# A change to a kernel

A Trainium2 kernel in raw Bass. Each change is traced through the code before it is run; then its result is given, and at the end why.

## The inputs

The reference program's inputs, by name, type and shape:

~~~text
x: float32 [16, 128, 1024]
ctx_4096: float32 [16, 128, 1024]
g_xattn: float32 [1]
g_ffn: float32 [1]
L0_xattn_Wq: float32 [1024, 1024]
L0_xattn_Wk: float32 [1024, 256]
L0_xattn_Wv: float32 [1024, 256]
L0_xattn_Wo: float32 [1024, 1024]
L0_ffn_W_gate: float32 [2752, 1024]
L0_ffn_W_up: float32 [2752, 1024]
L0_ffn_W_down: float32 [1024, 2752]
~~~

## The kernel

This version passes the check below. Parts that the changes do not touch are left out, as marked.

~~~python
from contextlib import ExitStack
import concourse.bass as bass
from concourse import mybir
P = 128
BATCH, SEQ, D = 16, 128, 1024
HEADS, KV_HEADS, HD = 32, 8, 32
GQ = HEADS // KV_HEADS
F = 2752
EPS = 1e-5
SCALE = float(HD) ** -0.5
TOK = 512
NB = TOK // SEQ
NG = BATCH // NB
K8 = D // P
HALF = 512
NH = D // HALF
NQ = D // P
NKV = 2 * KV_HEADS * HD // P
NC = NQ + NKV
CS = 4
NO = D // P
RS = 4
UNITS = NB * NH * GQ
PAIRS = UNITS // 2
H2 = P // 2
YN = NB * NH
# ... lines 27 to 33 stand in the diff
FR = F % P
FT = QUADS + 1
PROD = 7
PRODS = PROD * QUADS + 4
SPLITS = PROD * QUADS + 2
COMBS = 5 * QUADS + 1
TRIPS = 9
RING = 3
FIRST = (0, 3, 6)
TILES = (3, 3, 2)
PASSES = len(TILES)
# ... lines 45 to 59 left out
def gated_cross_attention_ffn(nc, x, ctx_t, wc, wr, wf, wm, wd, g_xattn, g_ffn, x1d, hd, out):
    with ExitStack() as ctx:
# ... lines 62 to 75 left out
        x1 = at("x1", [P, NB, D], F32, o_x1)
        pt_h = at("pt_h", [P, 2, 4, 2 * P], F32R, o_x1)
        pt_l = at("pt_l", [P, 2, 4, 2 * P], F32R, o_x1 + 8192)
        kc_h = at("kc_h", [P, 2, TOK], F32R, o_kc)
        kc_l = at("kc_l", [P, 2, TOK], F32R, o_kc + 4096)
# ... lines 81 to 83 left out
        xn = at("xn", [P, 2, D], F32, o_pb)
# ... lines 85 to 92 left out
        kb_h = at("kb_h", [P, NB, HALF], F32R, o_kb)
        kb_l = at("kb_l", [P, NB, HALF], F32R, o_kb + 8192)
# ... lines 95 to 97 left out
        vp_h = at("vp_h", [P, 2, 4, P], F32R, o_vp)
        vp_l = at("vp_l", [P, 2, 4, P], F32R, o_vp + 4096)
# ... lines 100 to 153 left out
        def sem(name):
            return ctx.enter_context(nc.semaphore(name))
# ... lines 156 to 167 left out
        x1_out = sem("x1_out")
# ... lines 169 to 175 left out
        v_hi, v_lo = sem("v_hi"), sem("v_lo")
        k_hi, k_lo = sem("k_hi"), sem("k_lo")
        xt1_hi, xt1_lo = sem("xt1_hi"), sem("xt1_lo")
        wc_used = sem("wc_used")
        o_first = sem("o_first")
        o_done = sem("o_done")
        s_done = sem("s_done")
        pt_done = sem("pt_done")
        pv_done = sem("pv_done")
        kv_done = sem("kv_done")
        kt_done = sem("kt_done")
        xt1_done = sem("xt1_done")
# ... lines 188 to 194 stand in the diff
        inverted = sem("inverted")
        normed = sem("normed")
        k_nat = sem("k_nat")
        x1_add = sem("x1_add")
        st1, st2 = sem("st1"), sem("st2")
        mv1_ready, mv2_ready = sem("mv1_ready"), sem("mv2_ready")
        mvx_ready = sem("mvx_ready")
        ve_ready = sem("ve_ready")
        rs1, rs2 = sem("rs1"), sem("rs2")
        xn1_ready = sem("xn1_ready")
        xa_in, xb_in = sem("xa_in"), sem("xb_in")
# ... lines 206 to 262 left out
        def _(sp):
            def load_wc(g, i):
                sp.wait_ge(wc_lo, wcn(g, i) - 1)
                sp.dma_start(wc_raw[:, i % 2, :], wc[i]).then_inc(wc_in[i % 2], 16)
            def load_wr(g, i):
                if i > 0:
                    sp.wait_ge(wr_lo, g * NO + (i if i != 7 else 5))
                sp.dma_start(wr_raw[:, :], wr[i]).then_inc(wr_in, 16)
            def load_ct(G, b, src):
                if b >= 2:
                    sp.wait_ge(ct_lo, G * NB + (b - 1))
# ... lines 274 to 283 stand in the diff
                load_wc(g, 6)
                load_wr(g, 1)
                load_wc(g, 7)
# ... lines 287 to 294 stand in the diff
                    sp.dma_start(xa[:, :, :], x1d[0:NB].rearrange("t p n -> p t n")).then_inc(xa_in, 16)
                    sp.dma_start(xb[:, :, :], x1d[NB:2 * NB].rearrange("t p n -> p t n")).then_inc(xb_in, 16)
                    load_fraw(0, 0, 0)
                sp.wait_ge(pt_done, g * UNITS + UNITS)
                for i in (5, 6):
                    sp.dma_start(wo_raw[:, i - 5, :], wr[i]).then_inc(wo_in[i - 5], 16)
                if not last:
                    load_xn(g, 0)
                    load_xn(g, 1)
                    load_wc(g, 10)
                    load_wc(g, 11)
                sp.wait_ge(pv_done, g * PAIRS + PAIRS)
                if not last:
                    for b in range(2):
                        load_ct(g + 1, b, ctx_t[bass.ds(g * NB + (NB + b), 1), :, :].rearrange("o p n -> (o p) n"))
                load_wr(g, 7)
                src = x[g * NB:(g + 1) * NB] if last else x[bass.ds(g * NB, NB), :, :]
                sp.dma_start(x1[:, :, :], src.rearrange("t p n -> p t n")).then_inc(x1_in, 16)
# ... lines 313 to 327 stand in the diff
                    sp.wait_ge(xp_done, 28 * s + 21)
                elif c == 1 and s == 0:
                    sp.wait_ge(xp_done, 16)
                elif c == 1:
                    sp.wait_ge(y_done, y_count(s, 0, 0))
                elif c > 1:
                    sp.wait_ge(w_lo, splits(s, c - 2, i, PROD))
                if c == QUADS:
                    sp.dma_start(fraw[par][:, 0, :], wm[:, :]).then_inc(fraw_in[par], 16)
                else:
                    src = wf[c] if isinstance(i, int) else wf[bass.ds(i * 2 + c, 1), :, :].rearrange("o p n -> (o p) n")
                    sp.dma_start(fraw[par][:, :, :].rearrange("p a n -> p (a n)"), src).then_inc(fraw_in[par], 16)
# ... lines 340 to 346 left out
            def store_h(s, c, i):
# ... lines 348 to 350 left out
                else:
                    dst = hd[s][c] if isinstance(i, int) else hd[s][bass.ds(i * 2 + c, 1), :, :].rearrange("o p n -> (o p) n")
                    sp.dma_start(dst, hb[:, :, :].rearrange("p a n -> p (a n)")).then_inc(h_out, 16)
            def load_down(s, p, f, i):
                n = step(s, p, f)
                k = n % RING
                cols = slice(FIRST[p] * P, (FIRST[p] + TILES[p]) * P)
                wide = slice(0, TILES[p] * P)
                if p == 0 and f == 0:
                    sp.wait_ge(h_out, 16 * (FT * s + 2 * RING) + 1)
                elif p == 0 and f == 2 * RING:
# ... lines 362 to 366 left out
                if f == FT - 1:
                    sp.dma_start(hr[k][0:FR, wide], hd[s][f, 0:FR, cols]).then_inc(bh_in[k], 16)
                    sp.dma_start(hr[k][FR:2 * FR, wide], hd[s][f, 0:FR, cols]).then_inc(bm_in, 16)
                    sp.dma_start(dr[k][:, :], wd[f]).then_inc(bw_in[k], 16)
                elif isinstance(i, int):
                    sp.dma_start(hr[k][:, wide], hd[s][f, :, cols]).then_inc(bh_in[k], 16)
                    sp.dma_start(dr[k][:, :], wd[f]).then_inc(bw_in[k], 16)
                else:
                    sp.dma_start(hr[k][:, wide], hd[s][bass.ds(i * 3 + f, 1), :, cols].rearrange("o p n -> (o p) n")
                                 ).then_inc(bh_in[k], 16)
                    sp.dma_start(dr[k][:, :], wd[bass.ds(i * 3 + f, 1), :, :].rearrange("o p n -> (o p) n")
# ... lines 378 to 398 left out
            def down(s):
                more = s + 1 < NS
                if more:
                    sp.wait_ge(x1_out, 16 * (BATCH - 1) + 1)
# ... lines 403 to 433 left out
            sp.sem_inc(x1_out, 1)
            sp.sem_inc(h_out, 1)
            for h in range(2):
                cols = slice(h * HALF, (h + 1) * HALF)
                sp.dma_start(ct_raw[:, 0, cols], ctx_t[0, :, cols]).then_inc(ct_in[0] if h else ct_first, 16)
                for i in range(NKV):
                    sp.dma_start(kv_raw[:, i, cols], wc[NQ + i, :, cols]).then_inc(kv_in[i][h], 16)
            sp.dma_start(gates[:, 0:1], bass.AP(g_xattn.tensor, 0, [[0, P], [1, 1]])).then_inc(gates_in, 16)
            sp.dma_start(gates[:, 1:2], bass.AP(g_ffn.tensor, 0, [[0, P], [1, 1]])).then_inc(gates_in, 16)
            load_ct(0, 1, ctx_t[1])
            sp.dma_start(x1[:, :, :], x[0:NB].rearrange("t p n -> p t n")).then_inc(first_in, 16)
# ... lines 445 to 448 left out
            for i in (2, 3):
                load_wc(0, i)
# ... lines 451 to 459 left out
        def _(pool):
            nc.gpsimd.memset(mhalf[:, :], -0.5)
            nc.gpsimd.memset(ident[:, :], 0.0).then_inc(ident_zero, 1)
            pool.wait_ge(ident_zero, 1)
            nc.gpsimd.affine_select(out=ident[:, :], in_=ident[:, :], compare_op=ALU.not_equal, fill=1.0,
                                    base=0, pattern=[[-1, P]], channel_multiplier=1).then_inc(consts, 1)
            pool.wait_ge(consts, 1)
            def rsqrt1(G, t, calls):
                pool.wait_ge(mv1_ready, G * NB + (t + 1))
                pool.sem_inc(passed, 1)
                nc.gpsimd.tensor_scalar(ve[:, t:t + 1], mv[:, t, 1:2], EPS, None, ALU.add).then_inc(ve_ready, 1)
                pool.wait_ge(ve_ready, calls)
                nc.gpsimd.tensor_tensor(rstd[:, t:t + 1], ve[:, t:t + 1], mhalf[:, :], ALU.pow).then_inc(rs1, 1)
# ... lines 473 to 482 stand in the diff
                    r = bass.AP(rinv, (n % 4) * 4, [[16, P], [1, 4], [0, P]])
                    nc.gpsimd.tensor_tensor(p, p, r, ALU.mult).then_inc(normed, 1)
                if not last:
                    for t in range(NB):
                        rsqrt1(g + 1, t, g * NB + (NB + t + 1))
            def rsqrt2(s):
                own = slice(8 * s, 8 * s + 8)
                pool.wait_ge(mv2_ready, 8 * s + 8)
                nc.gpsimd.tensor_scalar(ve2[:, own], mv2[:, own, 1], EPS, None, ALU.add).then_inc(ve_ready, 1)
                pool.wait_ge(ve_ready, BATCH + s + 1)
                nc.gpsimd.tensor_tensor(rstd2[:, own], ve2[:, own], bass.AP(mhalf, 0, [[1, P], [0, 8]]),
# ... lines 494 to 521 left out
            def weight_sums(s, c, i):
# ... lines 523 to 526 left out
                elif s > 0:
# ... lines 528 to 572 left out
        def _(act):
            def copy(out, in_, scale=1.0):
                return nc.scalar.activation(out, in_, ACT.Copy, scale=scale)
            def split_wc(g, i):
                act.wait_ge(wc_in[i % 2], wc_arrived(g, i))
                copy(column_slot(i)[0], wc_raw[:, i % 2, :].rearrange("p (k m) -> p k m", k=K8)).then_inc(wc_hi, 1)
# ... lines 579 to 596 left out
            def kt_out(G, b):
                act.wait_ge(kt_done, G * NB + (b + 1))
                copy(kc_h[:, :, b * P:(b + 1) * P],
                     ps[:, 2 + b % 2, 0:2 * P].rearrange("p (a m) -> p a m", a=2)).then_inc(k_hi, 1)
            def xt_out(G, t):
                for h in range(2):
                    act.wait_ge(xt1_done, G * 8 + (2 * t + h + 1))
                    copy(xt_h[:, 4 * h:4 * h + 4, t * P:(t + 1) * P],
                         ps[:, 4 + 2 * (t % 2) + h, :].rearrange("p (k m) -> p k m", k=4)).then_inc(xt1_hi, 1)
            def q_out(g, i):
                act.wait_ge(wc_used, g * NQ + (i + 1))
                copy(qo_h[0:H2, i, :], ps[0:H2, q_bank(i), :], SCALE)
                copy(qo_l[H2:P, i, :], ps[H2:P, q_bank(i), :], SCALE).then_inc(q_hi, 1)
            def pt_out(g, n):
                m, gi = n // 2, n % 2
                act.wait_ge(pt_done, g * UNITS + (n + 1))
                if m >= 2:
                    act.wait_ge(pv_done, g * PAIRS + (m - 1))
                copy(pt_h[:, m % 2, :, gi * P:(gi + 1) * P],
                     ps[:, 3 + n % 2, :].rearrange("p (j q) -> p j q", j=4)).then_inc(pt_hi, 1)
            def exps(g, n):
                act.wait_ge(maxed, g * UNITS + (n + 1))
                if n >= 4:
                    act.wait_ge(pt_done, g * UNITS + (n - 3))
                for j in range(4):
                    ins = nc.scalar.activation(pb[:, n % 4, j * P:(j + 1) * P], ps[:, n % 3, j * P:(j + 1) * P],
                                               ACT.Exp, bias=nmx[:, n % 4, j:j + 1],
                                               accum_out=sums[:, n % 4, j:j + 1])
                ins.then_inc(exped, 1)
            def o_out(g, m):
                k, b = m // NB, m % NB
                act.wait_ge(pv_done, g * PAIRS + (m + 1))
# ... lines 629 to 634 stand in the diff
                act.wait_ge(x1_out, g * (16 * NB) + 1)
                for n in range(STEPS + 1):
                    if n >= 7 and n % 2 == 1:
                        o_out(g, (n - 7) // 2)
                    if 3 <= n < UNITS + 3:
                        pt_out(g, n - 3)
                    if n < UNITS:
                        exps(g, n)
                    if n % 4 == 2 and n < UNITS - 8:
                        q_out(g, n // 4 + 2)
                    for i in COL_STEP:
                        if COL_STEP[i] == n and not (last and i >= NQ):
                            split_wc(g, i)
                    for i in ROW_STEP:
                        if ROW_STEP[i] == n:
                            split_wr(g, i)
                for e in range(4):
                    act.wait_ge(o_first, g * 4 + (e + 1))
                    split_wr(g, 4 + e)
                if not last:
                    G = g + 1
                    split_wc(g, NQ + 2)
                    split_wc(g, NQ + 3)
                    split_ct(G, 0)
# ... lines 659 to 678 stand in the diff
                par = c % 2
                if c > 0:
                    act.wait_ge(p_done, prods(s, c - 1, i, j + 1))
                elif s == 0 and j in (0, 1):
                    act.wait_ge(pt_done, NG * UNITS)
                elif s == 0 and j in (2, 3):
                    act.wait_ge(wr_lo, (NG - 1) * NO + 7)
                elif s == 0:
                    act.wait_ge(xp_done, 12)
                    act.wait_ge(ts_ready, 16)
                elif j == 1:
                    act.wait_ge(b_lo, 2 * STEPS_B * s)
                elif j in (2, 3):
                    act.wait_ge(xp_done, 28 * s + 28)
                elif j > 3:
# ... lines 694 to 698 left out
                elif j in (4, 5):
# ... lines 700 to 737 left out
            def first_quad():
# ... lines 739 to 748 left out
                act.wait_ge(x1_out, 16 * (BATCH - 1) + 1)
# ... lines 750 to 772 left out
            def down_hi(s, p, f, i):
                n = step(s, p, f)
                k = n % RING
                wide = slice(0, TILES[p] * P)
                if f >= RING:
                    act.wait_ge(f_done, i * 3 + stepped(s, p, f - RING))
                elif p > 0 and f == RING - 1:
                    act.wait_ge(y_done, y_count(s, p, 0))
                elif p > 0:
                    act.wait_ge(f_done, stepped(s, p - 1, FT + f - RING))
                elif f == 1:
                    act.wait_ge(p_done, prods(s, QUADS - 1, 0, PROD))
                elif f == 2:
# ... lines 786 to 795 left out
            for h in range(2):
                ks, cols = slice(4 * h, 4 * h + 4), slice(h * HALF, (h + 1) * HALF)
                act.wait_ge(ct_in[0] if h else ct_first, 16)
                copy(ct_h[:, 0, ks, :], ct_raw[:, 0, cols].rearrange("p (k m) -> p k m", k=4)
                     ).then_inc(ct_hi if h else first_hi, 1)
                for i in range(NKV):
                    act.wait_ge(kv_in[i][h], 16)
                    copy(wc_h[:, i, ks, :], kv_raw[:, i, cols].rearrange("p (k m) -> p k m", k=4)
# ... lines 804 to 809 left out
            kv_out(0, 1)
            split_ct(0, 3)
            kt_out(0, 0)
            xt_out(0, 0)
            kv_out(0, 2)
            kt_out(0, 1)
            xt_out(0, 1)
            split_wc(0, 0)
            xt_out(0, 2)
            xt_out(0, 3)
# ... lines 820 to 826 stand in the diff
                body(g, False)
            body(NG - 1, True)
            weight_hi(0, 0, 0, 0)
            first_tokens_hi(range(0, 4))
            weight_hi(0, 0, 0, 1)
            weight_hi(0, 0, 0, 2)
            first_tokens_hi(range(4, 6))
            weight_hi(0, 0, 0, 3)
            first_tokens_hi(range(6, 8))
            for s in range(NS):
                more = s + 1 < NS
# ... lines 838 to 867 left out
        def _(dve):
            def minus(out, whole, hi):
                return nc.vector.tensor_tensor(out, whole, hi.bitcast(F32), ALU.subtract)
            def split_wc(g, i):
                dve.wait_ge(wc_hi, wcn(g, i) + 1)
                hi, lo = column_slot(i)
                minus(lo, wc_raw[:, i % 2, :].rearrange("p (k m) -> p k m", k=K8), hi).then_inc(wc_lo, 1)
# ... lines 875 to 882 left out
            def v_out(G, b):
                dve.wait_ge(v_hi, G * NB + (b + 1))
                minus(vc_l[:, b, :], ps[:, b % 2, 2 * P:4 * P], vc_h[:, b, :]).then_inc(v_lo, 1)
            def k_out(G, b):
                dve.wait_ge(k_hi, G * NB + (b + 1))
                minus(kc_l[:, :, b * P:(b + 1) * P], ps[:, 2 + b % 2, 0:2 * P].rearrange("p (a m) -> p a m", a=2),
                      kc_h[:, :, b * P:(b + 1) * P]).then_inc(k_lo, 1)
            def xt_out(G, t):
                for h in range(2):
                    dve.wait_ge(xt1_hi, G * 8 + (2 * t + h + 1))
                    where = (slice(None), slice(4 * h, 4 * h + 4), slice(t * P, (t + 1) * P))
                    minus(xt_l[where], ps[:, 4 + 2 * (t % 2) + h, :].rearrange("p (k m) -> p k m", k=4),
                          xt_h[where]).then_inc(xt1_lo, 1)
            def q_out(g, i):
                dve.wait_ge(q_hi, g * NQ + (i + 1))
                for q, rows, others in ((qo_h, slice(0, H2), slice(H2, P)), (qo_l, slice(H2, P), slice(0, H2))):
# ... lines 899 to 914 stand in the diff
                    dst = bass.AP(vp, (m % 2) * 4 * P, [[8 * P, P], [P + HD, 4], [1, HD]])
                    ins = nc.vector.tensor_copy(dst, vc[:, b, a * P:(a + 1) * P].rearrange("p (j d) -> p j d", j=4).bitcast(F32))
                ins.then_inc(vp_built, 1)
            def row_max(g, n):
                dve.wait_ge(s_done, g * UNITS + (n + 1))
                nc.vector.tensor_reduce(nmx[:, n % 4, :], ps[:, n % 3, :].rearrange("p (j k) -> p j k", j=4),
                                        AX_X, ALU.max, negate=True).then_inc(maxed, 1)
            def invert(g, n):
                dve.wait_ge(exped, g * UNITS + (n + 1))
                nc.vector.reciprocal(rinv[:, n % 4, :], sums[:, n % 4, :]).then_inc(inverted, 1)
            def pt_out(g, n):
                m, gi = n // 2, n % 2
                dve.wait_ge(pt_hi, g * UNITS + (n + 1))
                where = (slice(None), m % 2, slice(None), slice(gi * P, (gi + 1) * P))
                minus(pt_l[where], ps[:, 3 + n % 2, :].rearrange("p (j q) -> p j q", j=4), pt_h[where]).then_inc(pt_lo, 1)
            def o_out(g, m):
                k, b = m // NB, m % NB
                dve.wait_ge(o_hi, g * PAIRS + (m + 1))
                where = (slice(None), slice(2 * k, 2 * k + 2), slice(b * P, (b + 1) * P))
                minus(qo_l[where], ps[:, 5, 0:2 * P].rearrange("p (g q) -> p g q", g=2), qo_h[where]).then_inc(o_lo, 1)
            def stats1(G, t, src):
                for h in range(2):
                    ins = nc.vector.bn_stats(st[:, t % 2, 6 * h:6 * h + 6], src[:, h * HALF:(h + 1) * HALF])
                ins.then_inc(st1, 1)
                dve.wait_ge(st1, G * NB + (t + 1))
                dve.sem_inc(passed, 1)
                nc.vector.bn_aggr(mv[:, t, :], st[:, t % 2, :]).then_inc(mv1_ready, 1)
            def normalise1(G, t, src):
# ... lines 943 to 951 stand in the diff
                    place = x1[:, t, d * HALF:(d + 1) * HALF]
                    nc.vector.scalar_tensor_tensor(place, ps[:, 2 * t + d, :], tg[:, 0:1], place,
                                                   ALU.mult, ALU.add).then_inc(x1_add, 1)
                dve.wait_ge(x1_add, g * YN + (2 * n + 2))
                for h in range(2):
                    ins = nc.vector.bn_stats(st[:, t % 2, 6 * h:6 * h + 6], x1[:, t, h * HALF:(h + 1) * HALF])
                ins.then_inc(st2, 1)
                dve.wait_ge(st2, g * NB + (n + 1))
                dve.sem_inc(passed, 1)
                nc.vector.bn_aggr(mvx[:, t, :], st[:, t % 2, :]).then_inc(mvx_ready, 1)
                where = mv2[:, g * NB + t, :] if isinstance(g, int) else mv2[:, bass.ds(g * NB + t, 1), :].rearrange("p o n -> p (o n)")
# ... lines 963 to 973 stand in the diff
                q_out(g, 0)
                q_out(g, 1)
                for n in range(STEPS + 1):
                    if n < UNITS:
                        row_max(g, n)
                    if 1 <= n < UNITS + 1:
                        invert(g, n - 1)
                    if n % 4 == 3 and n < UNITS - 8:
                        q_out(g, n // 4 + 2)
                    for i in COL_STEP:
                        if COL_STEP[i] + 1 == n and not (last and i >= NQ):
                            split_wc(g, i)
                    for i in ROW_STEP:
                        if ROW_STEP[i] + 1 == n:
                            split_wr(g, i)
                    if n >= 7 and n % 2 == 1:
                        m = (n - 7) // 2
                        o_out(g, m)
                        if m + 2 < PAIRS:
# ... lines 993 to 1002 stand in the diff
                    dve.wait_ge(xb_in, 16)
                    for t in range(NB):
                        for h, where in enumerate((xa[:, t, :], xb[:, t, :])):
                            b = 4 * h + t
                            nc.vector.tensor_scalar(where, where, mv2[:, b, 0:1], rstd2[:, b:b + 1],
                                                    ALU.subtract, ALU.mult).then_inc(xs_ready, 1)
                for e in range(4):
                    split_wr(g, 4 + e)
                if not last:
                    G = g + 1
                    split_wc(g, NQ + 2)
                    split_wc(g, NQ + 3)
                    split_ct(G, 0)
# ... lines 1016 to 1048 stand in the diff
                dve.wait_ge(rs2, s + 1)
                dve.wait_ge(xs_in[t % 2], 32 * (t // 2 + 1))
                for h in range(2):
                    b = 8 * s + 4 * h + t
                    where = xs[t % 2][:, h, :]
                    nc.vector.tensor_scalar(where, where, mv2[:, b, 0:1], rstd2[:, b:b + 1],
                                            ALU.subtract, ALU.mult).then_inc(xs_ready, 1)
            def first_tokens_lo(ns):
                for n in ns:
                    dve.wait_ge(xp_hi, n + 1)
                    minus(xop_l[n // 4][:, n % 4, :], ps[:, 6 + n % 2, :], xop_h[n // 4][:, n % 4, :]).then_inc(xp_lo, 1)
# ... lines 1060 to 1115 left out
            def first_quad():
                first_tokens_lo(range(8, 12))
                add_attention(NG - 1, LAST_ORDER[3], 3)
# ... lines 1119 to 1141 left out
            def down_lo(s, p, f, i):
                n = step(s, p, f)
                k = n % RING
                wide = slice(0, TILES[p] * P)
# ... lines 1146 to 1165 left out
            for h in range(2):
                ks, cols = slice(4 * h, 4 * h + 4), slice(h * HALF, (h + 1) * HALF)
                dve.wait_ge(ct_hi if h else first_hi, 1)
                minus(ct_l[:, 0, ks, :], ct_raw[:, 0, cols].rearrange("p (k m) -> p k m", k=4),
                      ct_h[:, 0, ks, :]).then_inc(ct_lo if h else first_lo, 1)
                for i in range(NKV):
                    dve.wait_ge(wc_hi if h else first_hi, i + (1 if h else 2))
                    minus(wc_l[:, i, ks, :], kv_raw[:, i, cols].rearrange("p (k m) -> p k m", k=4),
# ... lines 1174 to 1177 left out
            stats1(0, 0, x1[:, 0, :])
            stats1(0, 1, x1[:, 1, :])
            normalise1(0, 0, x1[:, 0, :])
            v_out(0, 0)
            split_ct(0, 2)
            stats1(0, 2, x1[:, 2, :])
            normalise1(0, 1, x1[:, 1, :])
            v_out(0, 1)
            split_ct(0, 3)
            stats1(0, 3, x1[:, 3, :])
            normalise1(0, 2, x1[:, 2, :])
            k_out(0, 0)
            xt_out(0, 0)
            normalise1(0, 3, x1[:, 3, :])
            v_out(0, 2)
            k_out(0, 1)
            xt_out(0, 1)
            split_wc(0, 0)
            xt_out(0, 2)
            xt_out(0, 3)
# ... lines 1198 to 1204 stand in the diff
                body(g, False)
            body(NG - 1, True)
            add_attention(NG - 1, LAST_ORDER[0], 0)
            first_tokens_lo(range(0, 4))
            add_attention(NG - 1, LAST_ORDER[1], 1)
            for j in range(3):
                weight_lo(0, 0, 0, j)
            first_tokens_lo(range(4, 6))
            weight_lo(0, 0, 0, 3)
            first_tokens_lo(range(6, 8))
            add_attention(NG - 1, LAST_ORDER[2], 2)
# ... lines 1216 to 1254 left out
        def _(pe):
            def three(out, w_hi_, w_lo_, m_h, m_l, first, last, goes_on=False):
                pe.matmul(out, w_hi_, m_h, start=first, stop=False, skip_group_check=goes_on)
                pe.matmul(out, w_hi_, m_l, start=False, stop=False, skip_group_check=goes_on)
                return pe.matmul(out, w_lo_, m_h, start=False, stop=last, skip_group_check=goes_on)
# ... lines 1260 to 1264 left out
                return ins
            def q_tile(g, i, ks):
                if ks[0] == 0:
                    pe.wait_ge(wc_lo, wcn(g, i) + 1)
                    if i >= 4:
                        pe.wait_ge(q_lo, g * NQ + (i - 1))
                ins = column_tile(ps[:, q_bank(i), :], i, ks)
                if ks[-1] == K8 - 1:
                    ins.then_inc(wc_used, 1)
            def scores(g, n):
# ... lines 1275 to 1281 stand in the diff
                for q, cols in ((qo_h, slice(0, 2 * P)), (qo_l, slice(2 * P, 4 * P))):
                    pe.matmul(ps[:, n % 3, cols], q[:, iq, toks], kb_h[:, b, cols], start=True, stop=False)
                    ins = pe.matmul(ps[:, n % 3, cols], q[:, iq, toks], kb_l[:, b, cols], start=False, stop=True)
                ins.then_inc(s_done, 1)
            def transpose_p(g, n):
                pe.wait_ge(normed, g * UNITS + (n + 1))
                if n >= 2:
                    pe.wait_ge(pt_lo, g * UNITS + (n - 1))
                for j in range(4):
                    ins = pe.transpose(ps[:, 3 + n % 2, j * P:(j + 1) * P], pb[:, n % 4, j * P:(j + 1) * P], ident[:, :])
                ins.then_inc(pt_done, 1)
            def weigh_values(g, m):
                pe.wait_ge(pt_lo, g * UNITS + (2 * m + 2))
# ... lines 1295 to 1297 left out
                for j in range(4):
                    ins = three(ps[:, 5, 0:2 * P], vp_h[:, m % 2, j, :], vp_l[:, m % 2, j, :],
                                pt_h[:, m % 2, j, :], pt_l[:, m % 2, j, :], j == 0, j == 3)
                ins.then_inc(pv_done, 1)
            def o_part(e, t, d):
                toks, cols = slice(t * P, (t + 1) * P), slice(d * HALF, (d + 1) * HALF)
                return three(ps[:, 2 * t + d, :], qo_h[:, e, toks], qo_l[:, e, toks],
                             wr_h[:, e % RS, cols], wr_l[:, e % RS, cols], e == 0, e == NO - 1)
            def kv(G, b, ks=range(K8)):
                if ks[-1] == K8 - 1:
                    pe.wait_ge(ct_lo, G * NB + (b + 1))
                if b >= 2:
                    pe.wait_ge(v_lo, G * NB + (b - 1))
# ... lines 1311 to 1316 left out
            def kt(G, b):
                pe.wait_ge(k_nat, G * NB + (b + 1))
                if b >= 2:
                    pe.wait_ge(k_lo, G * NB + (b - 1))
                for a in range(2):
                    ins = pe.transpose(ps[:, 2 + b % 2, a * P:(a + 1) * P], kn[:, b % 2, a * P:(a + 1) * P], ident[:, :])
                ins.then_inc(kt_done, 1)
            def xt1(G, t, src):
                pe.wait_ge(xn1_ready, G * NB + (t + 1))
                for h in range(2):
                    if t >= 2:
                        pe.wait_ge(xt1_lo, G * 8 + (2 * (t - 2) + h + 1))
                    for c in range(4):
                        k = 4 * h + c
                        ins = pe.transpose(ps[:, 4 + 2 * (t % 2) + h, c * P:(c + 1) * P],
                                           src[:, k * P:(k + 1) * P], ident[:, :])
                    ins.then_inc(xt1_done, 1)
            def body(g, last):
# ... lines 1335 to 1340 stand in the diff
                q_part(0)
                q_part(1)
                for n in range(STEPS):
                    if n < UNITS - 10:
                        q_part(n + 2)
                    if n < UNITS:
                        scores(g, n)
                    if 3 <= n < UNITS + 3:
                        transpose_p(g, n - 3)
                    w = n - (UNITS - 10)
                    if 0 <= w < 4 * NH:
# ... lines 1352 to 1359 left out
                    if n > UNITS:
                        if n == UNITS + 1:
                            pe.wait_ge(exped, g * UNITS + UNITS)
                        for w in (2 * (n - UNITS - 1), 2 * (n - UNITS - 1) + 1):
# ... lines 1364 to 1374 left out
                if last:
# ... lines 1376 to 1386 left out
                for t in range(0 if last else NB):
# ... lines 1388 to 1393 left out
                if not last:
                    G = g + 1
                    pe.wait_ge(wc_lo, wcn(g, NQ + 3) + 1)
                    pe.wait_ge(x1_add, g * YN + 2)
                    kv(G, 0)
                    kv(G, 1)
                    pe.wait_ge(x1_add, g * YN + 4)
                    kt(G, 0)
                    pe.wait_ge(x1_add, g * YN + 6)
                    xt1(G, 0, xn[:, 0, :])
                    pe.wait_ge(x1_add, g * YN + 8)
# ... lines 1405 to 1415 stand in the diff
                    pe.wait_ge(x1_add, (NG - 1) * YN + 2)
                else:
                    pe.wait_ge(xp_lo, n - 1)
                if j == 0:
                    pe.wait_ge(xs_ready, 8)
                elif j in (1, 2):
                    pe.wait_ge(ts_ready, 8)
                elif j == 4:
                    pe.wait_ge(ts_ready, 12)
                elif j == 6:
                    pe.wait_ge(ts_ready, 16)
                src, o = ((xa, 0), (t2, 0), (t1, 0), (xa, HALF), (xb, 0), (xb, HALF), (t4, 0))[j]
                for t in range(NB):
                    ins = pe.transpose(ps[:, 6 + n % 2, t * P:(t + 1) * P], src[:, t, o + k * P:o + (k + 1) * P], ident[:, :])
                ins.then_inc(xp_done, 1)
            def pair_tokens(s, t, j):
                n = 28 * s + PROD * t + j
                v = xs[t % 2]
                src = (v[:, 0, 0:HALF], ts[:, 1, :], ts[:, 0, :], v[:, 0, HALF:D], v[:, 1, 0:HALF], v[:, 1, HALF:D], ts[:, 2, :])
# ... lines 1435 to 1437 left out
                for k in range(KH):
                    ins = pe.transpose(ps[:, 6 + n % 2, k * P:(k + 1) * P], src[j][:, k * P:(k + 1) * P], ident[:, :])
                ins.then_inc(xp_done, 1)
            def product(s, c, i, n, jw, jx, bank, first, last, tokens=None):
                pe.wait_ge(w_lo, splits(s, c, i, (jw if c < QUADS else jw // 3) + 1))
                for k in range(KH):
                    ins = three(ps[:, bank, :], w_h[jw][:, k, :], w_l[jw][:, k, :], xop_h[jx][:, k, :], xop_l[jx][:, k, :],
                                first and k == 0, last and k == KH - 1, not first)
# ... lines 1446 to 1449 left out
            def quad(s, c, i):
# ... lines 1451 to 1455 left out
                elif s > 0:
# ... lines 1457 to 1500 left out
            def down_step(s, p, f, i, tokens=None):
# ... lines 1502 to 1504 left out
                for idx in range(NH * TILES[p]):
                    toks, cols = slice(idx // NH * P, (idx // NH + 1) * P), slice(idx % NH * HALF, (idx % NH + 1) * HALF)
# ... lines 1507 to 1509 left out
                    elif f == 0 and idx == 0:
                        pe.wait_ge(comb, combs(s, QUADS, 0, 0))
                        pe.wait_ge(silu, twos(s, QUADS, 0, 0))
                    elif f == 0 and idx == 4:
                        pe.wait_ge(silu, twos(s, QUADS, 0, 1))
                    elif f == 0 and idx == 5:
                        pe.wait_ge(comb, combs(s, QUADS, 0, 1))
                    if f == FT - 1:
                        pe.matmul(bank, hh[k][:, toks], dh[k][:, cols], start=False, stop=False)
                        ins = pe.matmul(bank, hh[k][:, toks], dl[k][:, cols], start=False, stop=True)
                        ins.then_inc(y_done, 1)
                    else:
                        ins = three(bank, hh[k][:, toks], hl[k][:, toks], dh[k][:, cols], dl[k][:, cols],
# ... lines 1523 to 1528 left out
            pe.wait_ge(first_lo, 1 + NKV)
            kv(0, 0, range(4))
            pe.wait_ge(wc_lo, NKV)
            kv(0, 0, range(4, K8))
            kv(0, 1)
            kt(0, 0)
            xt1(0, 0, x1[:, 0, :])
            kv(0, 2)
            kt(0, 1)
            xt1(0, 1, x1[:, 1, :])
            xt1(0, 2, x1[:, 2, :])
# ... lines 1540 to 1546 stand in the diff
            for s in range(NS):
                more = s + 1 < NS
                if s == 0:
                    first_quad()
                else:
                    quad(s, 0, 0)
                    pe.wait_ge(y_free, y_count(s, 0, 0))
                with pe.Fori(0, TRIPS) as i:
                    for c in (1, 2):
                        quad(s, c, i)
                quad(s, QUADS - 2, 0)
                quad(s, QUADS - 1, 0)
                mixed(s)
                for p in range(PASSES):
                    for f in range(RING):
# ... lines 1562 to 1564 left out
                        elif more and p == 1 and f == 1:
# ... lines 1566 to 1570 left out
                    for f in range(9, 12):
# ... lines 1572 to 1574 left out
                        elif more and f == 10:
# ... lines 1576 to 1581 left out
def kernel(x, ctx_4096, g_xattn, g_ffn, L0_xattn_Wq, L0_xattn_Wk, L0_xattn_Wv, L0_xattn_Wo,
# ... lines 1583 to 1589 left out
    def heads(w):
        return w.reshape(D, 2, 4, GQ, HD).transpose(0, 1, 3, 2, 4).reshape(D, D)
# ... lines 1592 to 1614 left out
~~~

## The check

Each version is built for the chip and then run in the instruction-level simulator with its race detector on. The run must end, and the outputs must be finite and agree with the reference within bounds. A version can fail by a data race, a semaphore race, a deadlock, NaN or inf, wrong values, a read of memory that it has not written, or a refusal by the build. The simulator fills memory that was never written with NaN and refuses most reads of bytes that still belong to an earlier tile.

## Change 1, to the kernel above

~~~diff
--- before.py
+++ after.py
@@ -27,7 +27,7 @@
 STEPS = UNITS + 5
 COL_STEP = {5: 0, 6: 5, 7: 9, 8: 32, 9: 33}
 ROW_STEP = {0: 1, 1: 13, 2: 17, 3: 21}
-KB_STEPS = (12, 13, 17, 20)
+KB_DMAS = 12 * 16
 NS = 2
 KH = K8 // 2
 QUADS = F // P
@@ -188,7 +188,8 @@
         passed = sem("passed")
         tg_ready = sem("tg_ready")
         kb_zero = sem("kb_zero")
-        kb_built = sem("kb_built")
+        vp_zero = sem("vp_zero")
+        kb_in = [sem(f"kb_in{b}") for b in range(NB)]
         vp_built = sem("vp_built")
         maxed = sem("maxed")
         exped = sem("exped")
@@ -274,10 +275,28 @@
                 sp.dma_start(ct_raw[:, b % 2, :], src).then_inc(ct_in[b % 2], 16)
             def load_xn(g, t):
                 if t >= 2:
-                    sp.wait_ge(xt1_done, g * 8 + (8 + 2 * (t - 2) + 2))
-                sp.dma_start(xn[:, t % 2, :], x[bass.ds(g * NB + (NB + t), 1), :, :].rearrange("o p n -> (o p) n")
+                    sp.sem_inc(passed, 1)
+                    sp.wait_ge(x1_out, g * (16 * NB) + 16 * (t - 1) + 1)
+                    sp.sem_inc(passed, 1)
+                sp.dma_start(xn[:, t, :] if t < 2 else x1[:, t - 2, :], x[bass.ds(g * NB + (NB + t), 1), :, :].rearrange("o p n -> (o p) n")
                              ).then_inc(xn_in[t % 2], 16)
+            def place_keys(g, a, b):
+                if a == 0:
+                    sp.wait_ge(kb_zero, g + 1)
+                    sp.sem_inc(passed, 1)
+                    sp.wait_ge(k_lo, g * NB + (b + 1))
+                else:
+                    sp.wait_ge(s_done, g * UNITS + (8 + 2 * b + 2))
+                keys = slice(b * P, (b + 1) * P)
+                for j in range(4):
+                    src, cols = slice(j * HD, (j + 1) * HD), slice(j * P, (j + 1) * P)
+                    sp.dma_start(kb_l[src, b, cols].bitcast(F32), kc_l[src, a, keys].bitcast(F32)).then_inc(kb_in[b], 16)
+                    for half in range(2):
+                        rows = slice(half * H2 + j % 2 * HD, half * H2 + j % 2 * HD + HD)
+                        sp.dma_start(kb_h[rows, b, cols].bitcast(F32), kc_h[src, a, keys].bitcast(F32)).then_inc(kb_in[b], 16)
             def body(g, last):
+                for b in range(NB):
+                    place_keys(g, 0, b)
                 load_wc(g, 4)
                 load_wr(g, 0)
                 load_wc(g, 5)
@@ -287,8 +306,13 @@
                 if not last:
                     load_wc(g, 8)
                     load_wc(g, 9)
-                for i in (2, 3, 4):
-                    load_wr(g, i)
+                place_keys(g, 1, 0)
+                place_keys(g, 1, 1)
+                load_wr(g, 2)
+                place_keys(g, 1, 2)
+                place_keys(g, 1, 3)
+                load_wr(g, 3)
+                load_wr(g, 4)
                 if last:
                     sp.wait_ge(wc_used, NG * NQ)
                     sp.wait_ge(x1_out, 16 * 8 + 1)
@@ -313,15 +337,18 @@
                 if not last:
                     for b in range(2, NB):
                         load_ct(g + 1, b, ctx_t[bass.ds(g * NB + (NB + b), 1), :, :].rearrange("o p n -> (o p) n"))
+                if not last:
+                    load_wc(g + 1, 0)
+                    load_wc(g + 1, 1)
                 for n, t in enumerate(LAST_ORDER if last else range(NB)):
                     sp.wait_ge(x1_add, g * YN + (2 * n + 2))
+                    if not last and n in (1, 2):
+                        load_xn(g, n + 1)
                     dst = x1d[g * NB + t] if last else x1d[bass.ds(g * NB + t, 1), :, :].rearrange("o p n -> (o p) n")
                     sp.dma_start(dst, x1[:, t, :]).then_inc(x1_out3 if last and t == NB - 1 else x1_out, 16)
                 if not last:
-                    load_xn(g, 2)
-                    load_xn(g, 3)
-                    for i in range(4):
-                        load_wc(g + 1, i)
+                    load_wc(g + 1, 2)
+                    load_wc(g + 1, 3)
             def load_fraw(s, c, i):
                 par = c % 2
                 if c == 0 and s > 0:
@@ -473,10 +500,10 @@
             def body(g, last):
                 pool.wait_ge(kv_done, g * NB + NB)
                 pool.sem_inc(passed, 1)
-                for buf in (kb_h, kb_l, vp_h, vp_l):
-                    ins = nc.gpsimd.memset(buf[:, :, :].bitcast(F32) if buf in (kb_h, kb_l)
-                                           else buf[:, :, :, :].bitcast(F32), 0.0)
-                ins.then_inc(kb_zero, 1)
+                nc.gpsimd.memset(kb_h[:, :, :].bitcast(F32), 0.0)
+                nc.gpsimd.memset(kb_l[:, :, :].bitcast(F32), 0.0).then_inc(kb_zero, 1)
+                nc.gpsimd.memset(vp_h[:, :, :, :].bitcast(F32), 0.0)
+                nc.gpsimd.memset(vp_l[:, :, :, :].bitcast(F32), 0.0).then_inc(vp_zero, 1)
                 for n in range(UNITS):
                     pool.wait_ge(inverted, g * UNITS + (n + 1))
                     p = pb[:, n % 4, :].rearrange("p (j k) -> p j k", j=4)
@@ -629,6 +656,7 @@
                 copy(qo_h[:, 2 * k:2 * k + 2, b * P:(b + 1) * P],
                      ps[:, 5, 0:2 * P].rearrange("p (g q) -> p g q", g=2)).then_inc(o_hi, 1)
             def body(g, last):
+                kt_out(g, 3)
                 split_wc(g, 4)
                 q_out(g, 0)
                 q_out(g, 1)
@@ -659,20 +687,19 @@
                     split_ct(G, 1)
                     kv_out(G, 0)
                     split_ct(G, 2)
+                    split_wc(G, 0)
                     kv_out(G, 1)
                     split_ct(G, 3)
                     kt_out(G, 0)
                     xt_out(G, 0)
                     xt_out(G, 1)
+                    split_wc(G, 1)
                     kv_out(G, 2)
                     kt_out(G, 1)
+                    xt_out(G, 2)
+                    xt_out(G, 3)
                     kv_out(G, 3)
                     kt_out(G, 2)
-                    split_wc(G, 0)
-                    xt_out(G, 2)
-                    kt_out(G, 3)
-                    split_wc(G, 1)
-                    xt_out(G, 3)
                     split_wc(G, 2)
                     split_wc(G, 3)
             def weight_hi(s, c, i, j):
@@ -820,7 +847,6 @@
             split_wc(0, 1)
             kv_out(0, 3)
             kt_out(0, 2)
-            kt_out(0, 3)
             split_wc(0, 2)
             split_wc(0, 3)
             with act.Fori(0, NG - 1) as g:
@@ -899,16 +925,6 @@
                     ins = nc.vector.scalar_tensor_tensor(q[others, i, :], ps[rows, q_bank(i), :], SCALE,
                                                          q[rows, i, :].bitcast(F32), ALU.mult, ALU.subtract)
                 ins.then_inc(q_lo, 1)
-            def build_kb(g, a, b):
-                for j in range(4):
-                    for half in range(2):
-                        rows = slice(half * H2 + j % 2 * HD, half * H2 + j % 2 * HD + HD)
-                        src = slice(j * HD, (j + 1) * HD)
-                        keys, cols = slice(b * P, (b + 1) * P), slice(j * P, (j + 1) * P)
-                        nc.vector.tensor_copy(kb_h[rows, b, cols], kc_h[src, a, keys].bitcast(F32))
-                        if rows == src:
-                            ins = nc.vector.tensor_copy(kb_l[rows, b, cols], kc_l[src, a, keys].bitcast(F32))
-                ins.then_inc(kb_built, 1)
             def build_vp(g, m):
                 a, b = m // NB // 2, m % NB
                 for vp, vc in ((vp_h, vc_h), (vp_l, vc_l)):
@@ -943,9 +959,11 @@
                 dve.wait_ge(rs1, G * NB + (t + 1))
                 nc.vector.tensor_scalar(src, src, mv[:, t, 0:1], rstd[:, t:t + 1],
                                         ALU.subtract, ALU.mult).then_inc(xn1_ready, 1)
+            def next_x(t):
+                return xn[:, t, :] if t < 2 else x1[:, t - 2, :]
             def stats1_next(G, t):
                 dve.wait_ge(xn_in[t % 2], (G - 1) * 32 + 16 * (t // 2 + 1))
-                stats1(G, t, xn[:, t % 2, :])
+                stats1(G, t, next_x(t))
             def add_attention(g, t, n):
                 dve.wait_ge(o_done, g * NB + (n + 1))
                 for d in range(NH):
@@ -963,11 +981,9 @@
                 dve.wait_ge(mvx_ready, g * NB + (n + 1))
                 nc.vector.tensor_copy(where, mvx[:, t, :]).then_inc(mv2_ready, 1)
             def body(g, last):
-                dve.wait_ge(kb_zero, g + 1)
-                dve.wait_ge(k_lo, g * NB + NB)
+                k_out(g, 3)
+                dve.wait_ge(vp_zero, g + 1)
                 dve.wait_ge(v_lo, g * NB + NB)
-                for b in range(NB):
-                    build_kb(g, 0, b)
                 build_vp(g, 0)
                 build_vp(g, 1)
                 split_wc(g, 4)
@@ -993,10 +1009,6 @@
                             build_vp(g, m + 2)
                     if 3 <= n < UNITS + 3:
                         pt_out(g, n - 3)
-                    if n in KB_STEPS:
-                        b = KB_STEPS.index(n)
-                        dve.wait_ge(s_done, g * UNITS + (8 + 2 * b + 2))
-                        build_kb(g, 1, b)
                 if last:
                     dve.wait_ge(rs2, 1)
                     dve.wait_ge(xa_in, 16)
@@ -1016,33 +1028,32 @@
                     split_ct(G, 1)
                     stats1_next(G, 0)
                     stats1_next(G, 1)
-                    normalise1(G, 0, xn[:, 0, :])
-                    normalise1(G, 1, xn[:, 1, :])
+                    normalise1(G, 0, next_x(0))
+                    normalise1(G, 1, next_x(1))
                 dve.wait_ge(x1_in, g * 16 + 16)
                 if not last:
-                    for t in range(NB):
+                    for t in range(3):
                         add_attention(g, t, t)
-                if not last:
+                    stats1_next(G, 2)
+                    add_attention(g, 3, 3)
+                    stats1_next(G, 3)
+                    normalise1(G, 2, next_x(2))
+                    normalise1(G, 3, next_x(3))
                     v_out(G, 0)
                     split_ct(G, 2)
+                    split_wc(G, 0)
                     v_out(G, 1)
                     split_ct(G, 3)
                     k_out(G, 0)
                     xt_out(G, 0)
                     xt_out(G, 1)
-                    stats1_next(G, 2)
+                    split_wc(G, 1)
                     v_out(G, 2)
                     k_out(G, 1)
-                    stats1_next(G, 3)
-                    normalise1(G, 2, xn[:, 0, :])
+                    xt_out(G, 2)
+                    xt_out(G, 3)
                     v_out(G, 3)
                     k_out(G, 2)
-                    normalise1(G, 3, xn[:, 1, :])
-                    split_wc(G, 0)
-                    xt_out(G, 2)
-                    k_out(G, 3)
-                    split_wc(G, 1)
-                    xt_out(G, 3)
                     split_wc(G, 2)
                     split_wc(G, 3)
             def normalise2(s, t):
@@ -1198,7 +1209,6 @@
             split_wc(0, 1)
             v_out(0, 3)
             k_out(0, 2)
-            k_out(0, 3)
             split_wc(0, 2)
             split_wc(0, 3)
             with dve.Fori(0, NG - 1) as g:
@@ -1275,7 +1285,12 @@
                 k, b, gi = n // 8, n % 8 // 2, n % 2
                 a, iq = k // 2, 2 * k + gi
                 pe.wait_ge(q_lo, g * NQ + (iq + 1))
-                pe.wait_ge(kb_built, g * (2 * NB) + (a * NB + b + 1))
+                if gi == 0:
+                    pe.wait_ge(kb_in[b], g * (2 * KB_DMAS) + KB_DMAS * (a + 1))
+                if n == 1:
+                    pe.wait_ge(v_lo, g * NB + NB)
+                elif n == 2:
+                    pe.wait_ge(k_lo, g * NB + NB)
                 if n >= 3:
                     pe.wait_ge(exped, g * UNITS + (n - 2))
                 toks = slice(b * P, (b + 1) * P)
@@ -1335,6 +1350,7 @@
                 pe.wait_ge(xt1_lo, g * 8 + 8)
                 pe.wait_ge(v_lo, g * NB + NB - 1)
                 q_tile(g, 0, range(K8))
+                kt(g, 3)
                 q_tile(g, 1, range(K8))
                 def q_part(w):
                     q_tile(g, 2 + w // 4, (w % 4 * 2, w % 4 * 2 + 1))
@@ -1405,11 +1421,10 @@
                     xt1(G, 1, xn[:, 1, :])
                     kv(G, 2)
                     kt(G, 1)
+                    xt1(G, 2, x1[:, 0, :])
+                    xt1(G, 3, x1[:, 1, :])
                     kv(G, 3)
                     kt(G, 2)
-                    xt1(G, 2, xn[:, 0, :])
-                    kt(G, 3)
-                    xt1(G, 3, xn[:, 1, :])
             def first_tokens(n):
                 j, k = n // 4, n % 4
                 if n < 2:
@@ -1540,7 +1555,6 @@
             xt1(0, 3, x1[:, 3, :])
             kv(0, 3)
             kt(0, 2)
-            kt(0, 3)
             with pe.Fori(0, NG - 1) as g:
                 body(g, False)
             body(NG - 1, True)
~~~

### Trace

1. Hunks in order.
 - Constants: `KB_STEPS` goes; `KB_DMAS = 192` arrives.
 - Semaphores: `kb_built` goes; `vp_zero` and `kb_in[0..3]` arrive.
 - SP: `load_xn` for t≥2 targets `x1[:, t-2]` behind `x1_out`; `place_keys` copies `kc_h/kc_l` to `kb_h/kb_l` by DMA; `load_wc(g+1, 0/1)` moves ahead of the x1 stores.
 - Pool: `kb_zero` now follows the kb memsets, `vp_zero` the vp memsets.
 - ACT: `kt_out(g,3)` moves to the body head; `split_wc(G,0/1)` and `xt_out(G,2/3)` move earlier.
 - DVE: `build_kb` goes; `k_out(g,3)` heads the body; stats of t=2 move ahead of the last `add_attention` call, stats of t=3 and normalise of t=2,3 right behind it.
 - PE: `scores` has new waits; `kt(g,3)` moves behind `q_tile(g,0)`; `xt1(G,2/3)` reads x1.

2. Are the copied rows the same? The old code wrote `kb_l` only where `rows == src`, so partitions j*32 on both sides; the new `kb_l[src, ...]` names the same. `kb_h` goes to both halves as before. DMAs per call: 4*(1+2)=12, times 16 gives 192, which equals `KB_DMAS`. Source and destination are both bitcast to F32, so no cast is asked of an SP queue; SBUF to SBUF is a plain copy with 32 partitions outermost. Legal.

3. Can a `kb_in[b]` wait be met early? UNITS = 4*2*4 = 32. Unit n=0 waits `kb_in[0]` ≥ 192 at g=0; n=16 (k=2, a=1) waits 384; n=24 repeats 384; at g=3, n=16 waits 3*384+384=1536. The a=1 batch is issued after `s_done` ≥ 8+2b+2, for b=0 ten units, so after unit 9, and PE passed the first wait before that. No two batches overlap, and the Trainium skill's DMA page says the full count means all data landed. Odd gi skips the wait, but its even neighbour on PE had it.

4. Is kb overwritten while read? The a=1 copy of b follows units 8+2b and 9+2b, the last a=0 readers. The memset of the next group waits `kv_done`, which PE raises after all scores; matmuls complete in order by the skill's TensorE page. The copies wait `kb_zero`, raised by the second kb memset; each Pool core reaches it after its own share of the first. Closed.

5. Does kc stay intact until the DMAs have read it? `place_keys(g,0,b)` waits `k_lo` ≥ g*4+b+1, after ACT wrote hi and DVE lo. Overwriting by `kt_out(G,0)` waits `kt_done`, from PE after units 16, 18, 20, 22 waited all four a=1 batches. Ordered.

6. PSUM around the delayed `kt(g,3)`: it writes bank 3 after `k_lo` ≥ g*4+2, so `k_out(g,1)` left that bank. Next user of bank 3 is `transpose_p(g,0)` at step 3; `elif n == 2: pe.wait_ge(k_lo, g * NB + NB)` precedes it. Unit 2 uses bank 2, last held by kt(2), under the same wait. Unit 1 uses bank 1, held by kv(3): `n == 1` waits `v_lo` full, and the K half was copied before `k_nat` g*4+4, awaited by `kt(g,3)`. Unit 0 uses bank 0: `v_lo` ≥ g*4+3 at the body head covers kv(2) there, and `q_lo` ≥ 8g+1 in `scores` covers `q_tile(g,0)`. `q_bank` is left out; the old code gave q_tile(0) and (1) no wait covering banks 2 or 3.

7. Deadlock at the body head? PE: q_tile(0) needs `split_wc(g,0)`, finished in the previous tail; then kt(3) needs `k_nat`. ACT starts with `kt_out(g,3)`, DVE with `k_out(g,3)`, SP with the four copies; none of PE, ACT, DVE needs SP until loads 4 and on, which follow. Pool waits `kv_done` only. It runs.

8. Middle: SP issues load_wc 8, 9 (wc_lo of splits 6, 7 at DVE steps 6, 10), then copies b=0,1 (s_done 10, 12), then `load_wr(2)`, waiting for `split_wr(1)` at DVE step 14, then b=2,3. Unit 16 needs b=0, unit 20 needs b=2. DVE step 14 precedes unit 20's need, and the old code already made unit 20 depend on DVE step 17. Unit 22 needs b=3, behind s_done 16. No cycle.

9. x1 reuse: `x1` is 16 KiB and shares bytes with `pt_h` (rows 0,1) and `pt_l`. Load t=2 comes at n=1: `x1_add` ≥ 8g+4 means DVE passed its `st2` wait for tile 0, so bn_stats has read it; `x1_out` ≥ 64g+17 with exactly one store of this group issued means that store and all older ones landed. Load t=3 at n=2: 64g+33 with two stores issued. Exact both times. Last trip g=2: 161 = 1+128+32. `xn_in[0]` is awaited at 32(G-1)+32, after t=0 was consumed.

10. Are the x1 rows read before pt overwrites them? PE reads them in xt1(G,2), xt1(G,3), then later raises `pt_done`, which ACT's `pt_out` waits; `pt_l` follows `pt_hi`. ACT also waits `x1_out` 64G+1. Closed.

11. Tail of DVE: add 0,1,2, stats(G,2), add 3, stats(G,3). stats(G,2) needs SP past x1_add 8g+4, already raised; stats(G,3) needs 8g+6, already raised. SP reaches that loop after `load_wc(g+1,0/1)`, which wait for splits 10, 11, earlier on DVE. `st[:,0]` is rewritten after `mvx_ready` of tile 2, `st[:,1]` after that of tile 3. Pool's rsqrt calls keep order and counts.

12. Tail order: PE kv0 kv1 kt0 xt0 xt1 kv2 kt1 xt2 xt3 kv3 kt2; ACT and DVE outputs follow that order. xt1(G,2) waits `xt1_lo` 8G+1, raised by xt_out(G,0) before. `split_wc(G,2)` waits only load 2, issued once split 0 is done. Fine.

13. Does `split_wc(G,0/1)` ahead of kv(G,3) overwrite K/V weights? `column_slot` is left out. The prologue already runs splits 0 and 1 before kv(0,3), and 2 and 3 after, the same partition kept here. No printed line shows a clash.

14. vp: DVE waits `vp_zero` g+1 before build_vp, after `v_lo` full. The removed DVE waits on kb_zero and k_lo served build_kb only; their PSUM side effect is replaced in step 6.

15. Forecast: no fault found. Riskiest is the x load over `x1[:,0]` and `x1[:,1]`, closed by the exact `x1_out` counts; what remains is the unseen slot map and any builder rule on F32-typed writers of F32R operands, where the memsets already write so.

Verdict before the run: it passes the check (chance of passing: 79 in 100).

### Result

The version passed the check. It also gave the right result on a Trainium2 chip.

## Why change 1 passed

A near version failed with a semaphore race:

~~~text
SemaphoreRace: SP (I-459) waits for semaphore $123 x1_out >= 17, which can be met by SP (I-447) (incremented it to 17) and also by SP (I-453) (incremented it to 33): on hardware the wait may pass after either.
~~~

From that version to this one:

~~~diff
--- before.py
+++ after.py
@@ -276,5 +276,7 @@
             def load_xn(g, t):
                 if t >= 2:
+                    sp.sem_inc(passed, 1)
                     sp.wait_ge(x1_out, g * (16 * NB) + 16 * (t - 1) + 1)
+                    sp.sem_inc(passed, 1)
                 sp.dma_start(xn[:, t, :] if t < 2 else x1[:, t - 2, :], x[bass.ds(g * NB + (NB + t), 1), :, :].rearrange("o p n -> (o p) n")
                              ).then_inc(xn_in[t % 2], 16)
@@ -341,8 +343,8 @@
                 for n, t in enumerate(LAST_ORDER if last else range(NB)):
                     sp.wait_ge(x1_add, g * YN + (2 * n + 2))
+                    if not last and n in (1, 2):
+                        load_xn(g, n + 1)
                     dst = x1d[g * NB + t] if last else x1d[bass.ds(g * NB + t, 1), :, :].rearrange("o p n -> (o p) n")
                     sp.dma_start(dst, x1[:, t, :]).then_inc(x1_out3 if last and t == NB - 1 else x1_out, 16)
-                    if not last and n in (1, 2):
-                        load_xn(g, n + 1)
                 if not last:
                     load_wc(g + 1, 2)
~~~

The riskiest access is the load of the next x rows over `x1[:, t - 2, :]` while the store of that same row may still be reading it. `load_xn` waits `x1_out` at `g * (16 * NB) + 16 * (t - 1) + 1`: 17 for t=2 and 33 for t=3 in the first group. In the passing version `load_xn(g, n + 1)` stands before the store of step n. At n=1 only one store of the group has been issued, so 17 needs all of it; at n=2 two have, so 33 needs both.

In the near version the call stood after the store. At n=1 two stores were then in flight on one semaphore, and its message names them: 17 from I-447, 33 from I-453. The wait for 17 could pass on increments of the second store with the first incomplete. The Trainium skill's DMA page gives the rule: two DMAs in flight sharing a semaphore can fill each other's count, and only the full count means all data landed.

That diff also adds two `sp.sem_inc(passed, 1)` lines. The moved call explains the message; whether either change alone would pass is not run.

The trace in hindsight. The forecast was right. Step 9 decided it: 64g+17 with one store issued, 64g+33 with two, and 161 for the last trip all recount.
Step 7 is false in "none of PE, ACT, DVE needs SP until loads 4 and on": PE's unit 0 waits `kb_in[0]` at 192, filled by SP's `place_keys` before load 4. The no-deadlock finding stands, since those copies need only `kb_zero` and `k_lo`.
Step 12's "issued once split 0 is done" is incomplete: load 2 also follows the store loop, so `x1_add` at 8g+8.
Step 14 is false in "served build_kb only": the old `kb_zero` was raised by the last of the four memsets, that of `vp_l`, so the old wait also guarded `build_vp`. The new `vp_zero` wait keeps that order, so the finding stands.
Step 6's "no wait covering banks 2 or 3" holds for the first group only. In later groups the old `xt1_lo` wait at 8g+8 was met by `xt_out(G, 3)`, which followed `k_out(G, 3)` on DVE.
Steps 6 (`q_bank`, the K half before `k_nat`) and 13 (`column_slot`) rested on left-out lines. The pass settles these for the check, and the doubt about F32-typed writers in the build.

To carry over. When a DMA load reuses a buffer that a store on a shared counting semaphore still reads, count the stores issued before the wait: its threshold must equal the total they can reach, unless the increments of every store beyond it are ordered after those it counts. Where nothing orders them so, place the wait before the next store.
